# A change to a kernel

A Trainium2 kernel in raw Bass. Each change is traced through the code before it is run; then its result is given, and at the end why.

## The inputs

From the reference program:

~~~python
kernel_name = 'mk_adaln_d1_jaxref_r4_884b7f'
~~~

The reference program's inputs, by name, type and shape:

~~~text
L0_attn_x: float32 [2, 1024, 512]
L0_attn_Wq: float32 [512, 2048]
L0_attn_Wk: float32 [512, 512]
L0_attn_Wv: float32 [512, 512]
L0_attn_Wo: float32 [2048, 512]
L0_ffn_w_gate_up: float32 [4096, 512]
L0_ffn_w_proj: float32 [512, 2048]
L0_c: float32 [2, 512]
L0_wmod: float32 [512, 3072]
~~~

## The kernel

This version passes the check below. Parts that the changes do not touch are left out, as marked.

~~~python
from contextlib import ExitStack
import concourse.bass as bass
import numpy as np
from concourse import mybir
ALU = mybir.AluOpType
ACT = mybir.ActivationFunctionType
AX = mybir.AxisListType
F32 = mybir.dt.float32
F32R = mybir.dt.float32r
BF16 = mybir.dt.bfloat16
P = 128
B, S, E = 2, 1024, 512
T = B * S
H, KVH, D = 32, 8, 64
GQ = H // KVH
HID = 4 * E
QG = 64
CT = E // P
NCH = T // 512
# ... lines 20 to 24 left out
SHIFT, SCALE, GATE = (0, 3), (1, 4), (2, 5)
# ... lines 26 to 33 left out
class Chain:
    def __init__(self, eng, sem, base=0):
        self.eng, self.sem, self.base, self.n = eng, sem, base, 0
    def done(self, ins):
        self.n += 1
        return ins.then_inc(self.sem, 1)
    def wait(self):
        self.eng.wait_ge(self.sem, self.base + self.n)
    def step(self, ins):
        self.done(ins)
        self.wait()
def rsqrt_steps(link, dve, act_sqrt, var, tmp, out):
    act_sqrt()
    link(dve.reciprocal(out, tmp))
    link(dve.tensor_tensor(tmp, out, out, ALU.mult))
# ... lines 49 to 65 stand in the diff
        var = sb("var", [P, 4], F32)
        tmp = sb("tmp", [P, 4], F32)
        rstd = sb("rstd", [P, 4], F32)
# ... lines 69 to 141 stand in the diff
                chain.wait()
                dve.tensor_scalar(var[:], mv[:, :, 1], LN_EPS, None, ALU.add).then_inc(var_ready, 1)
            def normalise(n):
                def root():
                    dve.wait_ge(sqrt_done, n + 1)
                rsqrt_steps(chain.step, dve, root, var[:], tmp[:], rstd[:])
# ... lines 148 to 230 stand in the diff
NT = len(TILES)
PAIRS = 8
LAG = 2
P_RING = 3
S_BANK, T_BANK, O_BANK, X_BANK = 0, 4, 6, 7
ROWS = [(0, 0), (0, 1), (0, 2), (0, 3), (1, 0), (1, 1), (1, 2), (1, 3)]
ROW_AT = [0, 1, 3, 4, 5, 6, 6, 7]
ROW_BANK = [0, 2, 0, 2, 0, 1, 2, 3]
ROW_FREED = [3, 2, 2, 2, 2, 3, 3, 4]
RB = PAIRS * len(ROWS)
ROWS_BEFORE = 8
X_USES = [("kv", 1, 1, 1), ("v", 1, 0, 7), ("qx", 1, 0, 9), ("qx", 1, 1, 14), ("qy", 1, 0, 19), ("qy", 1, 1, 24),
          ("kv", 0, 0, 31), ("kv", 0, 1, 36), ("v", 0, 0, 42), ("qx", 0, 0, 44), ("qx", 0, 1, 49), ("qy", 0, 0, 54),
          ("qy", 0, 1, 59), ("kv", 1, 0, 68)]
X_HERE = 6
LAST_ROW = {("qx", 0): 39, ("qy", 0): 55, ("qx", 1): 7, ("qy", 1): 23}
X_BODY = len(X_USES)
DEN_COLS = 32
UNITS, UNIT_STEPS = 6, 12
UW = 512
# ... lines 251 to 256 stand in the diff
        self.upto = [sum(amounts[:n + 1]) for n in range(len(amounts))]
        self.early = self.per - sum(amounts[:here]) if here is not None else 0
    def await_(self, eng, g, n):
        n, more = n % len(self.upto), n // len(self.upto)
        value = g * self.per + (self.upto[n] + self.early + more * self.per)
        if not (isinstance(value, int) and value <= 0):
            eng.wait_ge(self.sem, value)
WN = GQ * D + 2 * D
def load_weights(sp, wq, wk, wv, w_raw, w_in, g):
    for w, at, n in ((wq, 0, GQ * D), (wk, GQ * D, D), (wv, GQ * D + D, D)):
# ... lines 267 to 278 stand in the diff
        rot_s = sb("rot_s", [P, 2, 512], F32)
        rot_x = sb("rot_x", [P, 2, 512], F32)
        q_hl = sb("q_hl", [P, GQ, S], F32R)
# ... lines 282 to 288 stand in the diff
        rd_all = sb("rd_all", [D, 2, 512], F32)
        negm = sb("negm", [P, len(ROWS)], F32)
# ... lines 291 to 296 left out
        w_hat = sb("w_hat", [P, UW], BF16)
        gsum = sb("gsum", [P, NG], F32)
# ... lines 299 to 306 stand in the diff
        o_shifted = [sem("o_shifted%d" % i) for i in range(2)]
        x_ready, x_used, vt_ready, khi_ready, k_ready, vhi_ready = [sem(n) for n in (
            "x_ready", "x_used", "vt_ready", "khi_ready", "k_ready", "vhi_ready")]
        swapped, rotated, qhi_ready, qlo_ready, q_placed = [[sem("%s%d" % (n, i)) for i in range(2)] for n in (
            "swapped", "rotated", "qhi_ready", "qlo_ready", "q_placed")]
        rd_ready, rd_flipped, rd_out = [sem(n) for n in ("rd_ready", "rd_flipped", "rd_out")]
        rd_in = [sem("rd_in%d" % i) for i in range(2)]
        wf_in, abs_ready, sign_ready, gsum_ready, gscale_ready, above_ready, picked, hat_ready, dif_ready, mag_ready, tern_ready, tern_out = [
            sem("t_" + n) for n in ("in", "abs", "sign", "gsum", "gscale", "above", "picked", "hat", "dif", "mag", "tern", "out")]
        block = ctx.enter_context(nc.Block())
# ... lines 317 to 322 left out
        uses_x, uses_done = [Events(s, [1] * X_BODY, X_HERE) for s in (x_ready, x_used)]
# ... lines 324 to 330 left out
        BUF = [[n for n, x in enumerate(X_USES) if x[0] != "v" and x[2] == buf] for buf in range(2)]
# ... lines 332 to 339 left out
        pairs_rd, pairs_flip = [Events(s, [1] * PAIRS, None) for s in (rd_ready, rd_flipped)]
        pairs_out = Events(rd_out, [64] * PAIRS, None)
        units_in, units_out = [Events(s, [16] * UNITS, None) for s in (wf_in, tern_out)]
        units_abs, units_sign, units_sum, units_scale, units_above, units_picked, units_hat, units_dif, units_mag, units_tern = [
# ... lines 344 to 350 stand in the diff
                self.g, self.low, self.high = g, low, high
            def holds(self, back, first, last):
                return first <= self.low - back and self.high - back <= last
            def rows(self, T, delay):
                out = []
                for r in range(RB):
                    at = r // 8 * 9 + ROW_AT[r % 8] + delay
# ... lines 358 to 382 left out
            def blocks(self, T, delay):
                out = []
                for n in range(2 * PAIRS):
                    end = 9 * (n // 2) + (8 if n % 2 else BIG[n // 2 % 4])
                    for back in range(2):
                        if end + delay - STEPS * back == T and self.holds(back, 0, KVH - 1):
# ... lines 389 to 395 stand in the diff
            for g in range(KVH):
                for T in range(STEPS):
                    step(Body(g, g, g), T)
# ... lines 399 to 432 left out
        def _(sp):
# ... lines 434 to 455 left out
            def save_den(g, n):
                pairs_flip.await_(sp, g, n)
                for b in range(P // DEN_COLS):
                    rows = slice(DEN_COLS * b, DEN_COLS * b + DEN_COLS)
                    sp.dma_start(rden_dram[n % 2, :, rows], rd_turned[rows.start:rows.start + len(ROWS), n % 2, :]).then_inc(rd_out, 16)
            def spread_den(g, n):
                if n % 2 == 0:
                    pairs_out.await_(sp, g, n // 2)
                row = rden_dram[n // 2 % 2, GQ * (n % 2):GQ * (n % 2) + GQ, :].rearrange("(o h) q -> o (h q)", o=1)
                blocks_s.await_(sp, g, n - 2)
                sp.dma_start(rd_all[:, n % 2, :], row.broadcast_to([D, GQ * P])).then_inc(rd_in[n % 2], 16)
            def step(body, T):
# ... lines 468 to 473 left out
                for k in range(2):
                    for g, n in body.pairs(T, 5 + 2 * k):
# ... lines 476 to 492 stand in the diff
                    kv_vt.await_(pe, g, KV.index((n - 1) % X_BODY) - (len(KV) if n == 0 else 0))
            def project(g, n, k):
                kind, unit, part, _ = X_USES[n]
                if k == 0:
                    if n == X_HERE:
                        splits_lo.await_(pe, g, 0)
                    await_x(g, n)
                at = GQ * D if kind == "kv" else part * P
# ... lines 501 to 513 left out
            def turn_values(g, n):
                for t in range(ST):
                    i = pe.transpose(ps[:, X_BANK, t * D:(t + 1) * D], rot_c[D:P, t // 4, t % 4 * P:t % 4 * P + P],
                                     ident[D:P, D:P])
                i.then_inc(x_ready, 1)
# ... lines 519 to 524 stand in the diff
                            kv_lo.await_(pe, g, KV.index(n))
                            kv_hi.await_(pe, g, KV.index(n))
# ... lines 527 to 535 left out
                for k0 in range(0, nk, 512):
                    n = min(512, nk - k0)
                    bank = S_BANK + ROW_BANK[k] + k0 // 512
                    pe.matmul(ps[:, bank, 0:n], q, k_hh[:, unit, k0:k0 + n], start=True, stop=False)
                    ins = pe.matmul(ps[:, bank, 0:n], q, k_l0[:, unit, k0:k0 + n], start=False, stop=(k0 + n < nk))
# ... lines 541 to 546 stand in the diff
                for h in range(GQ):
                    ins = pe.transpose(ps[:, T_BANK + T % 2, h * P:(h + 1) * P],
                                       p_32[:, parity, h, column * P:(column + 1) * P], ident[:])
# ... lines 550 to 555 stand in the diff
                if j == 0:
                    blocks_o.await_(pe, g, block_ - 1)
                tiles_lo.await_(pe, g, T)
# ... lines 559 to 565 stand in the diff
                    turn(g, t)
                for g, t in body.tile(T, LAG):
                    values(g, t)
                for g, n, k in body.uses(T, 1, CT - 1, kinds=("kv", "qx", "qy")):
                    project(g, n, k + 1)
                for g, n, _ in body.uses(T, 0, kinds=("v",)):
                    turn_values(g, n)
                for g, r in body.rows(T, 0):
                    scores(g, r)
                for g, n, k in body.uses(T, 0, kinds=("kv", "qx", "qy")):
                    project(g, n, 0)
            bodies(pe, step)
        @block.scalar
        def _(act):
# ... lines 580 to 586 left out
            def shift(g, n):
                blocks_o.await_(act, g, n)
                act.dma_start(o_low[:, n % 2, :], o_sb[D:P, n % 2, :]).then_inc(o_shifted[n % 2], 16)
# ... lines 590 to 593 left out
            def high(g, T):
                tiles_t.await_(act, g, T)
                tiles_pv.await_(act, g, T - P_RING)
# ... lines 597 to 602 stand in the diff
            def exponentials(g, r):
# ... lines 604 to 606 left out
                s = ps[:, S_BANK:S_BANK + 4, :].rearrange("p b c -> p (b c)")[:, ROW_BANK[k] * 512:ROW_BANK[k] * 512 + nk]
# ... lines 608 to 620 stand in the diff
                    await_buffer(act, g, n)
                    act.copy(rot_c[D:P, buf, :], ps[D:P, X_BANK, :]).then_inc(vt_ready, 1)
                for g, n, _ in body.uses(T, 1, kinds=("v",)):
                    unit = X_USES[n][1]
                    uses_x.await_(act, g, n)
                    tiles_pv.await_(act, g, (36 if unit == 0 else 0) - 1)
                    act.copy(v_hl[:, unit, :, 0:D],
                             ps[:, X_BANK, :].rearrange("p (t d) -> p t d", d=D)).then_inc(vhi_ready, 1)
# ... lines 629 to 636 left out
                for g, n, _ in body.uses(T, 8, kinds=("kv",)):
                    _, unit, part, _ = X_USES[n]
# ... lines 639 to 656 left out
            bodies(act, step)
# ... lines 658 to 664 stand in the diff
                                  ALU.subtract).then_inc(plo_ready, 1)
            def maximum(g, r):
                _, _, i, _, _, k = row_of(r)
# ... lines 668 to 671 left out
            def rotary_products(g, n):
                kind, unit, part, _ = X_USES[n]
                buf = buf_of(n)
                uses_x.await_(dve, g, n)
                rows = D if kind == "kv" else P
# ... lines 677 to 680 left out
                else:
                    out = [r[:, buf, :].rearrange("p (q c) -> p q c", q=2) for r in (rot_c, rot_s)]
                    src = ps[:, X_BANK, :].rearrange("p (q c) -> p q c", q=2)
# ... lines 684 to 690 stand in the diff
                for g, n, _ in body.uses(T, 1, kinds=("v",)):
                    unit = X_USES[n][1]
                    v_high.await_(dve, g, V.index(n))
                    dve.tensor_tensor(v_hl[:, unit, :, D:P], ps[:, X_BANK, :].rearrange("p (t d) -> p t d", d=D),
                                      v_hl[:, unit, :, 0:D].bitcast(F32), ALU.subtract).then_inc(x_used, 1)
                for g, r in body.rows(T, 1):
                    maximum(g, r)
                for g, t in body.tile(T, 0):
# ... lines 699 to 704 stand in the diff
                    pairs_out.await_(dve, g, n - 2)
                    dve.transpose(rd_turned[:, n % 2, :], rd[:, n % 2, :]).then_inc(rd_flipped, 1)
                for g, u in body.units(T, 4):
                    units_abs.await_(dve, g, u)
                    dve.tensor_reduce(gsum[:], w_abs[:].rearrange("p (g e) -> p g e", e=QG), AX.X,
                                      ALU.add).then_inc(gsum_ready, 1)
                for g, u in body.units(T, 5):
                    units_sum.await_(dve, g, u)
                    dve.tensor_scalar(gscale[:], gsum[:], 1.0 / QG, 1e-8, ALU.mult, ALU.max).then_inc(gscale_ready, 1)
# ... lines 714 to 773 left out
HT = HALF // P
# ... lines 775 to 784 left out
        sb = lambda n, s, d: ctx.enter_context(nc.sbuf_tensor(n, s, d))
        sem = lambda n: ctx.enter_context(nc.semaphore(n))
# ... lines 787 to 789 left out
        xt = sb("xt_c", [P, 2, HT, E], F32)
# ... lines 791 to 794 left out
        ps = ctx.enter_context(nc.psum_tensor("ps_c", [P, 2, HT, 512], F32))
# ... lines 796 to 798 left out
        tern_in, ga_in, x_in = [[sem("c_%s%d" % (n, i)) for i in range(2)] for n in ("tern_in", "ga_in", "x_in")]
        o_in = [sem("c_o_in%d" % i) for i in range(O_RING)]
        turned, tern_out, id_ready = [sem("c_" + n) for n in ("turned", "tern_out", "id")]
        block = ctx.enter_context(nc.Block())
# ... lines 803 to 861 left out
            def turn(n, first, unit):
                pe.wait_ge(tern_in[unit % 2], n * (16 * TERNS // 2) + 16 * (unit // 2 + 1))
                if not (first and unit < 2):
                    pe.wait_ge(tern_out, n * TERNS + (unit - 1))
                for j in range(8):
                    i = pe.transpose(ps_t[:, unit % 2, j * P:(j + 1) * P], w_tern[:, unit % 2, j * P:(j + 1) * P], ident_b[:])
                i.then_inc(turned, 1)
# ... lines 869 to 925 left out
        def _(pool):
            pool.memset(free[:], 0.0).then_inc(x2_out[1], 16)
# ... lines 928 to 960 left out
class Rows:
    LN_LINKS = 8 + 5
    def __init__(self, nc, ctx):
        sb = lambda n, s: ctx.enter_context(nc.sbuf_tensor(n, s, F32))
        sem = lambda n: ctx.enter_context(nc.semaphore("d_" + n))
        self.x2, self.xn, self.sums = sb("x2_d", [P, 2, 4, E]), sb("xn_d", [P, 4, E]), sb("x2_c", [P, 2, HT, E])
        self.bst, self.mv = sb("bst_d", [P, 4, 6]), sb("mv_d", [P, 4, 2])
        self.var, self.tmp, self.rstd = [sb(n + "_d", [P, 2, 4]) for n in ("var", "tmp", "rstd")]
        self.x2_in = [sem("x2_in0"), sem("x2_in1")]
        self.link, self.var_ready, self.sqrt_done, self.xn_ready = [sem(n) for n in ("link_ln", "var", "sqrt", "xn")]
# ... lines 971 to 975 left out
    def statistics(self, dve, n, parity, between=None):
        chain = Chain(dve, self.link, n * self.LN_LINKS)
        dve.wait_ge(self.x2_in[parity], self.loads(n, parity))
        for t in range(4):
            chain.done(dve.bn_stats(self.bst[:, t, :], self.x2[:, parity, t, :]))
        chain.wait()
        if between is not None:
            between()
        for t in range(4):
            chain.done(dve.bn_aggr(self.mv[:, t, :], self.bst[:, t, :]))
        chain.wait()
        dve.tensor_scalar(self.var[:, 0], self.mv[:, :, 1], LN_EPS, None, ALU.add).then_inc(self.var_ready, 1)
    def root(self, act, n):
        act.wait_ge(self.var_ready, n + 1)
        act.activation(self.tmp[:, 0], self.var[:, 0], ACT.Sqrt).then_inc(self.sqrt_done, 1)
    def normalise(self, dve, n, parity):
        chain = Chain(dve, self.link, n * self.LN_LINKS + 8)
        rsqrt_steps(chain.step, dve, lambda: dve.wait_ge(self.sqrt_done, n + 1), self.var[:, 0], self.tmp[:, 0], self.rstd[:, 0])
        for t in range(4):
            i = dve.tensor_scalar(self.xn[:, t, :], self.x2[:, parity, t, :], self.mv[:, t, 0:1], self.rstd[:, 0, t:t + 1],
                                  ALU.subtract, ALU.mult)
        i.then_inc(self.xn_ready, 1)
def load_output_weights(sp, wo, wo_raw, wo_in, i):
    sp.dma_start(wo_raw[:, i % 2], wo[2 * i * P:2 * (i + 1) * P, :].rearrange("(k p) n -> p k n", p=P)).then_inc(wo_in[i % 2], 16)
def feed_forward(nc, x2_dram, gates_dram, out, ident, modT, gu_bf, wp_bf, gu_f, wp_f, rows, x2_out):
    with ExitStack() as ctx:
        sb = lambda n, s, d: ctx.enter_context(nc.sbuf_tensor(n, s, d))
        sem = lambda n: ctx.enter_context(nc.semaphore(n))
# ... lines 1004 to 1009 left out
        x2, xn, var, tmp, rstd, xn_ready = rows.x2, rows.xn, rows.var, rows.tmp, rows.rstd, rows.xn_ready
# ... lines 1011 to 1024 left out
        ps = ctx.enter_context(nc.psum_tensor("ps_d", [P, 8, 512], F32))
        Y_BANK, G_BANK = 0, 4
# ... lines 1027 to 1033 left out
        block = ctx.enter_context(nc.Block())
# ... lines 1035 to 1116 left out
        def modulate(act, n):
            act.wait_ge(tr_done, n + 1)
            act.wait_ge(mod_picked, n + 1)
            for k in range(CT):
                act.activation(xn[:, k, :], ps[:, G_BANK + k, :], ACT.Identity,
                               bias=modc[:, 0, k:k + 1], scale=modc[:, 1, k:k + 1]).then_inc(h32_ready, 1)
# ... lines 1123 to 1159 left out
        def _(pool):
            pool.memset(ones[:], 1.0).then_inc(one_ready, 1)
            pool.memset(free[:], 0.0).then_inc(out_done, 16)
            def body(n, parity, first, last):
                for m in range(MT):
                    pool.wait_ge(a_ready, n * MT + (m + 1))
                    if m == 0:
                        if not first:
                            pool.wait_ge(ssq_turned, n)
                        pool.tensor_tensor(ssq[:], a_32[:, 0, :], a_32[:, 0, :], ALU.mult).then_inc(ssq_ready, 1)
                    else:
                        pool.wait_ge(ssq_ready, n * MT + m)
                        pool.tensor_tensor(sq[:], a_32[:, m % 2, :], a_32[:, m % 2, :], ALU.mult).then_inc(sq_ready, 1)
                        pool.wait_ge(sq_ready, n * (MT - 1) + m)
                        pool.tensor_tensor(ssq[:], ssq[:], sq[:], ALU.add).then_inc(ssq_ready, 1)
            chunks(pool, body)
        @block.vector
        def _(dve):
            RMS_LINKS = 5
            def pick_mod(n):
                dve.tensor_copy(modc[:].unsqueeze(1), mod_n[:, bass.ds(n, 1)]).then_inc(mod_picked, 1)
            def statistics(n, parity):
                def between():
                    dve.wait_ge(h32_ready, CT * n)
                    pick_mod(n)
                rows.statistics(dve, n, parity, between)
            def split(n, parity, k):
                dve.wait_ge(h32_ready, n * CT + (k + 1))
                dve.tensor_copy(h_hi[:, parity, k, :], xn[:, k, :]).then_inc(h_split, 1)
                dve.wait_ge(h_split, n * CT + (k + 1))
                dve.tensor_tensor(h_lo[:, parity, k, :], xn[:, k, :], h_hi[:, parity, k, :].bitcast(F32), ALU.subtract).then_inc(h_ready, 1)
# ... lines 1191 to 1214 left out
                def low(m):
                    dve.wait_ge(ahi_ready, n * MT + (m + 1))
                    dve.tensor_tensor(a_lo[:, m % 2, :], a_32[:, m % 2, :], a_hi[:, m % 2, :].bitcast(F32),
                                      ALU.subtract).then_inc(alo_ready, 1)
# ... lines 1219 to 1250 left out
def transformer_block(nc, x, wq, wk, wv, wo, w_gu, w_p, c, wmod, cos_in, sin_in, mask_in, ident_in, out):
    rows = x.rearrange("b s e -> (b s) e")
    out_rows = out.rearrange("b s e -> (b s) e")
    dram = lambda n, s, d: nc.dram_tensor(n, s, d).ap()
    gates_dram = dram("gates", (2, NCH, E), F32)
    attention_out = dram("attention_out", (P + H * D, T), F32)
    ot_dram = attention_out[P:, :]
    rden_dram = dram("reciprocals", (2, len(ROWS), P), F32)
    ternary = dram("ternary", (P + 2 * HID, E), BF16)
    tern_gu = ternary[P:, :]
    tern_p = dram("ternary_down", (P + E, HID), BF16)[P:, :]
    x2_dram = dram("residual", (D + T, E), F32)[D:, :]
    with ExitStack() as outer:
        ident = outer.enter_context(nc.sbuf_tensor("ident", [P, P], F32))
        modT = outer.enter_context(nc.sbuf_tensor("modT", [P, 4, CT, B], F32))
        wo_raw = outer.enter_context(nc.sbuf_tensor("wo_raw", [P, 2, 2, E], F32))
        o_sb = outer.enter_context(nc.sbuf_tensor("o_sb", [P, 2, 512], F32))
        wo_in, o_out, x2_out = [[outer.enter_context(nc.semaphore("%s%d" % (n, i))) for i in range(2)] for n in (
            "c_wo_in", "b_o_out", "c_x2_out")]
        def load_first_weights(sp):
            for i in range(2):
                load_output_weights(sp, wo, wo_raw, wo_in, i)
        with ExitStack() as ctx:
            hT_hi = ctx.enter_context(nc.sbuf_tensor("hT_hi", [P, CT, T], F32R))
            hT_lo = ctx.enter_context(nc.sbuf_tensor("hT_lo", [P, CT, T], F32R))
            w_raw = ctx.enter_context(nc.sbuf_tensor("w_raw", [P, CT, WN], F32))
# ... lines 1277 to 1290 stand in the diff
            wo_lo = sb("wo_lo", [P, KT, E], F32R)
            gu_b = sb("gu_b", [P, CT * 2 * HID], BF16)
# ... lines 1293 to 1309 left out
    arrays.update(in_cos=cos, in_sin=sin, in_mask=np.where(k > q, np.float32(NEG), np.float32(0)).astype(np.float32),
                  in_identity=np.eye(P, dtype=np.float32))
# ... lines 1312 to 1317 left out
~~~

## The check

Each version is built for the chip and then run in the instruction-level simulator with its race detector on. The run must end, and the outputs must be finite and agree with the reference within bounds. A version can fail by a data race, a semaphore race, a deadlock, NaN or inf, wrong values, a read of memory that it has not written, or a refusal by the build. The simulator fills memory that was never written with NaN and refuses most reads of bytes that still belong to an earlier tile.

## Change 1, to the kernel above

~~~diff
--- before.py
+++ after.py
@@ -49,17 +49,40 @@
     link(dve.tensor_tensor(tmp, tmp, var, ALU.mult))
     link(dve.tensor_scalar(tmp, tmp, -0.5, 1.5, ALU.mult, ALU.add))
     link(dve.tensor_tensor(out, out, tmp, ALU.mult))
-def prologue(nc, x, c, wmod, ident_in, gates_dram, ident, modT, hT_hi, hT_lo, prefetch):
+class Vectors:
+    def __init__(self, nc, ctx, p_32):
+        sem = lambda n: ctx.enter_context(nc.semaphore("a_" + n))
+        self.cs = ctx.enter_context(nc.sbuf_tensor("cs", [P, B * CT], F32))
+        self.late = p_32[:].rearrange("p a h c -> p (a h c)")[:, 0:CT * 4 * E].rearrange("p (k v e) -> p k v e", k=CT, v=4)
+        self.late_in, self.late_done, self.late_rows, self.late_turned, self.modT_late = [sem(n) for n in (
+            "late_in", "late_mm", "late_rows", "late_turned", "modT_late")]
+        self.gate_copied, self.gate_link, self.gates_done, self.gates_out = [sem(n) for n in ("gcopied", "glink", "gates", "gout")]
+    def product(self, pe, out, wm, v):
+        for kc in range(CT):
+            i = pe.matmul(out, self.cs[:].rearrange("p (b k) -> p k b", b=B)[:, kc, :], wm[:, kc, v, :],
+                          start=(kc == 0), stop=(kc == CT - 1))
+        return i
+    def turn(self, pe, bank, row, ident):
+        for k in range(CT):
+            i = pe.transpose(bank[:, k * B:(k + 1) * B], row[:, k * P:(k + 1) * P], ident[0:B, 0:B])
+        return i
+def split_weights(act, w_raw, w_hi, k_scaled, whi_ready, scaled, before=None):
+    k_cols = w_raw[:, :, GQ * D:GQ * D + D]
+    act.activation(k_cols, k_cols, ACT.Copy, scale=D ** -0.5).then_inc(k_scaled, 1)
+    act.wait_ge(k_scaled, scaled)
+    if before is not None:
+        before()
+    act.copy(w_hi[:], w_raw[:]).then_inc(whi_ready, 1)
+def prologue(nc, x, c, wmod, ident_in, ident, modT, hT_hi, hT_lo, vectors, load_first, load_tables, w_in, w_raw, w_hi, w_lo,
+             k_scaled, whi_ready, w_ready):
     with ExitStack() as ctx:
         sb = lambda n, s, d: ctx.enter_context(nc.sbuf_tensor(n, s, d))
         sem = lambda n: ctx.enter_context(nc.semaphore(n))
         c_rows = sb("c_rows", [B * CT, P], F32)
         cs_rows = sb("cs_rows", [B * CT, P], F32)
-        cs = sb("cs", [P, B * CT], F32)
-        wm = sb("wm", [P, CT, 6, E], F32)
-        graw = sb("graw", [B, 2, E], F32)
-        gsgn = sb("gsgn", [B, 2, E], F32)
-        xt = sb("xt", [P, 2, 4, E], F32)
+        wm = sb("wm", [P, CT, 2, E], F32)
+        m_rows = sb("m_rows", [B, 2, E], F32)
+        xt = sb("xt", [P, NCH, 4, E], F32)
         xn = sb("xn", [P, 2, 4, E], F32)
         bst = sb("bst", [P, 4, 6], F32)
         mv = sb("mv", [P, 4, 2], F32)
@@ -69,73 +92,94 @@
         h32 = sb("h32", [P, CT, 512], F32)
         ps = ctx.enter_context(nc.psum_tensor("ps_a", [P, 8, 512], F32))
         H_RING, MOD_BANK, C_BANK = 6, 6, 7
-        LAYERS = [(SHIFT[n], SCALE[n]) for n in range(2)]
+        ROOT_AT = (0, 0, 1)
+        cs = vectors.cs
         c_in, id_in = sem("a_c_in"), sem("a_id_in")
-        x_in = [sem("a_x_in0"), sem("a_x_in1")]
+        x_in = [sem("a_x_in%d" % n) for n in range(NCH)]
         wm_in = [sem("a_wm_in0"), sem("a_wm_in1")]
-        gate_in = sem("a_gate_in")
         silu_done, c_turned, cs_ready = sem("a_silu"), sem("a_cT"), sem("a_cs")
-        mod_done, gates_mm, modT_done, gates_done, gates_out = (
-            sem("a_mod"), sem("a_gmm"), sem("a_modT"), sem("a_gates"), sem("a_gout"))
-        graw_copied = sem("a_graw")
+        mod_done, row_ready, mod_turned, modT_done = sem("a_mod"), sem("a_row"), sem("a_modturned"), sem("a_modT")
         link_dve, var_ready, sqrt_done = sem("a_link"), sem("a_var"), sem("a_sqrt")
-        xn_ready, tr_done, h_ready, split_done = sem("a_xn"), sem("a_tr"), sem("a_h"), sem("a_split")
+        xn_ready, tr_done, h_ready, h32_done, split_done = sem("a_xn"), sem("a_tr"), sem("a_h"), sem("a_h32"), sem("a_split")
         block = ctx.enter_context(nc.Block())
-        def modulate(act, n):
+        def cols_of(n):
+            return slice(512 * n, 512 * n + 512)
+        def mod_of(n, k):
             b = n * B // NCH
-            cols = slice(512 * n, 512 * n + 512)
-            if n == 0:
-                act.wait_ge(modT_done, 2)
-            for k in range(CT):
-                act.wait_ge(tr_done, CT * n + k + 1)
-                if n:
-                    act.wait_ge(split_done, CT * (n - 1) + k + 1)
-                bias, scale = modT[:, 0, k, b:b + 1], modT[:, 1, k, b:b + 1]
-                h = ps[:, (CT * n + k) % H_RING, :]
-                act.activation(h32[:, k, :], h, ACT.Identity, bias=bias, scale=scale)
-                act.activation(hT_hi[:, k, cols], h, ACT.Identity, bias=bias, scale=scale).then_inc(h_ready, 1)
+            return modT[:, 0, k, b:b + 1], modT[:, 1, k, b:b + 1]
+        def low(eng, n, k, done):
+            return eng.tensor_tensor(hT_lo[:, k, cols_of(n)], h32[:, k, :], hT_hi[:, k, cols_of(n)].bitcast(F32),
+                                     ALU.subtract).then_inc(done, 1)
         @block.sync
         def _(sp):
             sp.dma_start(c_rows[:], c.rearrange("b (k p) -> (b k) p", p=P)).then_inc(c_in, 16)
             sp.dma_start(ident[:], ident_in).then_inc(id_in, 16)
             wm_v = wmod.rearrange("(k p) (v e) -> p k v e", p=P, e=E)
             def load_x(n):
-                if n >= 2:
-                    sp.wait_ge(xn_ready, n - 1)
-                sp.dma_start(xt[:, n % 2], x[n * 512:(n + 1) * 512, :].rearrange("(t p) e -> p t e", p=P)).then_inc(x_in[n % 2], 16)
-            def load_mod(places, done):
-                for place in places:
-                    sp.dma_start(wm[:, :, place, :], wm_v[:, :, place, :]).then_inc(done, 16)
-            load_mod(LAYERS[0], wm_in[0])
+                sp.dma_start(xt[:, n], x[n * 512:(n + 1) * 512, :].rearrange("(t p) e -> p t e", p=P)).then_inc(x_in[n], 16)
+            sp.dma_start(wm[:, :, 0, :], wm_v[:, :, SHIFT[0], :]).then_inc(wm_in[0], 16)
             load_x(0)
-            load_x(1)
-            load_mod(LAYERS[1], wm_in[1])
-            load_mod(GATE, gate_in)
-            load_x(2)
-            load_x(3)
-            prefetch(sp)
-            sp.wait_ge(gates_done, 1)
-            for v in range(2):
-                for n in range(NCH):
-                    sp.dma_start(gates_dram[v, n:n + 1, :], graw[n * B // NCH:n * B // NCH + 1, v, :]).then_inc(gates_out, 16)
-            sp.wait_ge(gates_out, 16 * 2 * NCH)
+            sp.dma_start(wm[:, :, 1, :], wm_v[:, :, SCALE[0], :]).then_inc(wm_in[1], 16)
+            load_first(sp)
+            for n in range(1, NCH):
+                load_x(n)
+            load_tables(sp)
+            for v, place in enumerate((SHIFT[1], SCALE[1], GATE[0], GATE[1])):
+                sp.dma_start(vectors.late[:, :, v, :], wm_v[:, :, place, :]).then_inc(vectors.late_in, 16)
         @block.scalar
         def _(act):
+            def root(n):
+                act.wait_ge(var_ready, n + 1)
+                act.activation(tmp[:], var[:], ACT.Sqrt).then_inc(sqrt_done, 1)
+            def mod_row(v):
+                act.wait_ge(mod_done, v + 1)
+                act.copy(m_rows[:, v, :], ps[0:B, MOD_BANK + v, :]).then_inc(row_ready, 1)
+            def mod_columns(v):
+                act.wait_ge(mod_turned, v + 1)
+                act.activation(modT[:, v].rearrange("p k b -> p (k b)"), ps[:, MOD_BANK + v, 0:CT * B], ACT.Identity,
+                               bias=float(v)).then_inc(modT_done, 1)
+            def modulate(n, k):
+                act.wait_ge(tr_done, CT * n + k + 1)
+                shift, scale = mod_of(n, k)
+                h = ps[:, (CT * n + k) % H_RING, :]
+                if n < NCH - 1:
+                    if n:
+                        act.wait_ge(split_done, CT * (n - 1) + k + 1)
+                    act.activation(h32[:, k, :], h, ACT.Identity, bias=shift, scale=scale)
+                act.activation(hT_hi[:, k, cols_of(n)], h, ACT.Identity, bias=shift, scale=scale).then_inc(h_ready, 1)
             act.wait_ge(c_in, 16)
             act.activation(cs_rows[:], c_rows[:], ACT.Silu).then_inc(silu_done, 1)
+            mod_row(0)
+            root(0)
+            act.wait_ge(w_in, 48)
+            split_weights(act, w_raw, w_hi, k_scaled, whi_ready, 1)
+            mod_row(1)
+            mod_columns(0)
+            mod_columns(1)
+            act.wait_ge(modT_done, 2)
             for n in range(NCH):
-                act.wait_ge(var_ready, n + 1)
-                act.activation(tmp[:], var[:], ACT.Sqrt).then_inc(sqrt_done, 1)
-                if n:
-                    modulate(act, n - 1)
-            modulate(act, NCH - 1)
+                for k in range(CT):
+                    modulate(n, k)
+                    if n < NCH - 1 and k == ROOT_AT[n]:
+                        root(n + 1)
+        @block.gpsimd
+        def _(pool):
+            pool.wait_ge(whi_ready, 1)
+            pool.tensor_tensor(w_lo[:], w_raw[:], w_hi[:].bitcast(F32), ALU.subtract).then_inc(w_ready, 1)
+            for n in range(NCH - 1):
+                for k in range(CT):
+                    pool.wait_ge(h_ready, CT * n + k + 1)
+                    low(pool, n, k, split_done)
+            for k in range(0, CT, 2):
+                pool.wait_ge(h32_done, k + 1)
+                low(pool, NCH - 1, k, split_done)
         @block.vector
         def _(dve):
             chain = Chain(dve, link_dve)
             def statistics(n):
-                dve.wait_ge(x_in[n % 2], 16 * (n // 2 + 1))
+                dve.wait_ge(x_in[n], 16)
                 for t in range(4):
-                    chain.done(dve.bn_stats(bst[:, t, :], xt[:, n % 2, t, :]))
+                    chain.done(dve.bn_stats(bst[:, t, :], xt[:, n, t, :]))
                 chain.wait()
                 for t in range(4):
                     chain.done(dve.bn_aggr(mv[:, t, :], bst[:, t, :]))
@@ -148,83 +192,49 @@
                 if n >= 2:
                     dve.wait_ge(tr_done, CT * (n - 1))
                 for t in range(4):
-                    i = dve.tensor_scalar(xn[:, n % 2, t, :], xt[:, n % 2, t, :], mv[:, t, 0:1], rstd[:, t:t + 1],
+                    i = dve.tensor_scalar(xn[:, n % 2, t, :], xt[:, n, t, :], mv[:, t, 0:1], rstd[:, t:t + 1],
                                           ALU.subtract, ALU.mult)
                 i.then_inc(xn_ready, 1)
-            def split(n):
-                cols = slice(512 * n, 512 * n + 512)
-                for k in range(CT):
-                    dve.wait_ge(h_ready, CT * n + k + 1)
-                    dve.tensor_tensor(hT_lo[:, k, cols], h32[:, k, :], hT_hi[:, k, cols].bitcast(F32),
-                                      ALU.subtract).then_inc(split_done, 1)
-            def mod_vectors(layer):
-                m = ps[:, MOD_BANK, 0:2 * CT * B].rearrange("p (v k b) -> p v k b", v=2, k=CT)
-                dve.wait_ge(mod_done, layer + 1)
-                dve.tensor_copy(modT[:, 2 * layer], m[:, 0]).then_inc(modT_done, 1)
-                dve.tensor_scalar(modT[:, 2 * layer + 1], m[:, 1], 1.0, None, ALU.add).then_inc(modT_done, 1)
+            def last_h(k):
+                n = NCH - 1
+                dve.wait_ge(split_done, CT * (n - 1) + k + 1)
+                dve.wait_ge(h_ready, CT * n + k + 1)
+                shift, scale = mod_of(n, k)
+                dve.tensor_scalar(h32[:, k, :], ps[:, (CT * n + k) % H_RING, :], scale, shift, ALU.mult, ALU.add).then_inc(h32_done, 1)
             dve.wait_ge(c_turned, 1)
             dve.tensor_copy(cs[:], ps[:, C_BANK, 0:B * CT]).then_inc(cs_ready, 1)
-            statistics(0)
-            normalise(0)
-            statistics(1)
-            mod_vectors(0)
-            normalise(1)
-            split(0)
-            statistics(2)
-            normalise(2)
-            split(1)
-            mod_vectors(1)
-            statistics(3)
-            normalise(3)
-            split(2)
-            split(3)
-            dve.wait_ge(gates_mm, 2)
-            dve.tensor_copy(graw[:], ps[0:B, 6:8, :]).then_inc(graw_copied, 1)
-            dve.wait_ge(graw_copied, 1)
-            chain.step(dve.tensor_scalar(gsgn[:], graw[:], 0.0, 2.0, ALU.is_ge, ALU.mult))
-            chain.step(dve.tensor_scalar(gsgn[:], gsgn[:], -1.0, None, ALU.add))
-            chain.step(dve.tensor_tensor(graw[:], graw[:], gsgn[:], ALU.mult))
-            dve.scalar_tensor_tensor(out=graw[:], in0=graw[:], scalar=0.25, in1=gsgn[:], op0=ALU.max,
-                                     op1=ALU.mult).then_inc(gates_done, 1)
+            for n in range(NCH):
+                statistics(n)
+                normalise(n)
+            for k in range(CT):
+                last_h(k)
+                if k % 2:
+                    dve.wait_ge(h32_done, k + 1)
+                    low(dve, NCH - 1, k, link_dve)
         @block.tensor
         def _(pe):
-            def transposes(n):
-                pe.wait_ge(xn_ready, n + 1)
-                for k in range(CT):
-                    if CT * n + k >= H_RING:
-                        pe.wait_ge(h_ready, CT * n + k - H_RING + 1)
-                    for t in range(4):
-                        i = pe.transpose(ps[:, (CT * n + k) % H_RING, t * P:(t + 1) * P], xn[:, n % 2, t, k * P:(k + 1) * P], ident[:])
-                    i.then_inc(tr_done, 1)
-            def mod_products(layer):
-                pe.wait_ge(wm_in[layer], 32)
-                for v, place in enumerate(LAYERS[layer]):
-                    for k in range(CT):
-                        col = (v * CT + k) * B
-                        for kc in range(CT):
-                            i = pe.matmul(ps[:, MOD_BANK, col:col + B], wm[:, kc, place, k * P:(k + 1) * P],
-                                          cs[:].rearrange("p (b k) -> p k b", b=B)[:, kc, :], start=(kc == 0), stop=(kc == CT - 1))
-                i.then_inc(mod_done, 1)
-            def gate_product(v):
-                pe.wait_ge(gate_in, 32)
-                for kc in range(CT):
-                    i = pe.matmul(ps[0:B, 6 + v, :], cs[:].rearrange("p (b k) -> p k b", b=B)[:, kc, :], wm[:, kc, GATE[v], :],
-                                  start=(kc == 0), stop=(kc == CT - 1))
-                i.then_inc(gates_mm, 1)
+            def transposes(n, k):
+                if k == 0:
+                    pe.wait_ge(xn_ready, n + 1)
+                if CT * n + k >= H_RING:
+                    pe.wait_ge(h_ready, CT * n + k - H_RING + 1)
+                for t in range(4):
+                    i = pe.transpose(ps[:, (CT * n + k) % H_RING, t * P:(t + 1) * P], xn[:, n % 2, t, k * P:(k + 1) * P], ident[:])
+                i.then_inc(tr_done, 1)
             pe.wait_ge(id_in, 16)
             pe.wait_ge(silu_done, 1)
             pe.transpose(ps[:, C_BANK, 0:B * CT], cs_rows[:], ident[0:B * CT, 0:B * CT]).then_inc(c_turned, 1)
             pe.wait_ge(cs_ready, 1)
-            mod_products(0)
-            transposes(0)
-            transposes(1)
-            pe.wait_ge(modT_done, 2)
-            mod_products(1)
-            transposes(2)
-            pe.wait_ge(modT_done, 4)
-            gate_product(0)
-            transposes(3)
-            gate_product(1)
+            for v in range(2):
+                pe.wait_ge(wm_in[v], 16)
+                vectors.product(pe, ps[0:B, MOD_BANK + v, :], wm, v).then_inc(mod_done, 1)
+            transposes(0, 0)
+            for v in range(2):
+                pe.wait_ge(row_ready, v + 1)
+                vectors.turn(pe, ps[:, MOD_BANK + v, :], m_rows[:, v, :], ident).then_inc(mod_turned, 1)
+            for n in range(NCH):
+                for k in range(1 if n == 0 else 0, CT):
+                    transposes(n, k)
 STEPS = 72
 BIG = [7, 6, 5, 4]
 TILES = [(p, i, j) for p in range(4) for i in (BIG[p], 7 - BIG[p]) for j in range(i + 1)]
@@ -251,6 +261,8 @@
 NG = UW // QG
 START = 28
 W_HIGH, W_LOW, W_LOAD, WO_LOAD = 28, 29, 2, 4
+LATE_AT, LATE_TURN = (35, 41, 53, 58), 48
+GATE_STEPS, GATE_STORE = 59, 66
 class Events:
     def __init__(self, sem, amounts, here):
         self.sem, self.per = sem, sum(amounts)
@@ -267,12 +279,11 @@
         src = w.rearrange("(k p) (g n) -> g p k n", p=P, g=KVH)
         sp.dma_start(w_raw[:, :, at:at + n], src[bass.ds(g, 1)].rearrange("g p k n -> (g p) k n")).then_inc(w_in, 16)
 def attention(nc, wq, wk, wv, w_gu, w_p, consts_in, w_in, w_raw, cos, sin, mask, ident, hT_hi, hT_lo, ot_dram, rden_dram,
-              tern_gu, tern_p, o_sb, o_out, load_first_weights):
+              tern_gu, tern_p, o_sb, o_out, load_first_weights,
+              w_hi, w_lo, p_32, k_scaled, whi_ready, w_ready, vectors, modT, gates_dram):
     with ExitStack() as ctx:
         sb = lambda n, s, d: ctx.enter_context(nc.sbuf_tensor(n, s, d))
         sem = lambda n: ctx.enter_context(nc.semaphore("b_" + n))
-        w_hi = sb("w_hi", [P, CT, WN], F32R)
-        w_lo = sb("w_lo", [P, CT, WN], F32R)
         ident_b = sb("ident_b16", [P, P], BF16)
         mask_b = sb("mask_b16", [P, P], BF16)
         rot_c = sb("rot_c", [P, 2, 512], F32)
@@ -282,7 +293,6 @@
         k_hh = sb("k_hh", [P, B, S], F32R)
         k_l0 = sb("k_l0", [P, B, S], F32R)
         v_hl = sb("v_hl", [P, B, ST, P], F32R)
-        p_32 = sb("p_32", [P, 2, GQ, 9 * P], F32)
         p_hi = sb("p_hi", [P, P_RING, 512], F32R)
         p_lo = sb("p_lo", [P, P_RING, 512], F32R)
         o_low = sb("o_low", [D, 2, 512], F32)
@@ -299,8 +309,7 @@
         gscale = sb("gscale", [P, NG], BF16)
         above = sb("above", [P, NG], F32)
         ps = ctx.enter_context(nc.psum_tensor("ps_b", [P, 8, 512], F32))
-        consts_ready, pads_ready, k_scaled, whi_ready, w_ready = [sem(n) for n in (
-            "consts_ready", "pads_ready", "k_scaled", "whi_ready", "w_ready")]
+        consts_ready, pads_ready = [sem(n) for n in ("consts_ready", "pads_ready")]
         s_ready, max_ready, p_ready, t_ready, phi_ready, plo_ready, pv_done = [sem(n) for n in (
             "s_ready", "max_ready", "p_ready", "t_ready", "phi_ready", "plo_ready", "pv_done")]
         o_copied, o_added, o_scaled = sem("o_copied"), sem("o_added"), sem("o_scaled")
@@ -344,7 +353,7 @@
             Events(s, [1] * UNITS, None) for s in (abs_ready, sign_ready, gsum_ready, gscale_ready, above_ready, picked, hat_ready,
                                                    dif_ready, mag_ready, tern_ready)]
         splits_in = Events(w_in, [48], 0)
-        splits_scaled, splits_hi, splits_lo = [Events(s, [1], 0) for s in (k_scaled, whi_ready, w_ready)]
+        splits_hi, splits_lo = [Events(s, [1], 0) for s in (whi_ready, w_ready)]
         half = [slice(0, D), slice(D, P)]
         class Body:
             def __init__(self, g, low, high):
@@ -389,7 +398,9 @@
                             out.append((self.g - back if back else self.g, n))
                 return out
             def split(self, T, at):
-                return T == at and self.holds(0, -1, KVH - 2)
+                return T == at and self.holds(0, 0, KVH - 2)
+            def before(self, T, at):
+                return T == at and self.g < 0
         def bodies(eng, step):
             for T in range(START, STEPS):
                 step(Body(-1, -1, -1), T)
@@ -476,17 +487,22 @@
                         spread_den(g, 2 * n + k)
                 for g, n in body.blocks(T, LAG + 5):
                     store(g, n)
+                if body.before(T, GATE_STORE):
+                    sp.wait_ge(vectors.gates_done, 1)
+                    for v in range(2):
+                        for n in range(NCH):
+                            b = n * B // NCH
+                            sp.dma_start(gates_dram[v, n:n + 1, :], o_sb[b:b + 1, v, :]).then_inc(vectors.gates_out, 16)
                 if T == WO_LOAD and body.holds(0, KVH - 1, KVH - 1):
                     load_first_weights(sp)
                 if T == W_LOAD and body.holds(0, 0, KVH - 2):
                     sp.wait_ge(w_ready, body.g + 1)
                     load_weights(sp, wq, wk, wv, w_raw, w_in, body.g + 1)
             bodies(sp, step)
+            sp.wait_ge(vectors.gates_out, 16 * 2 * NCH)
             sp.wait_ge(tern_out, 16 * UNITS * KVH)
         @block.tensor
         def _(pe):
-            pe.wait_ge(consts_ready, 2)
-            pe.wait_ge(pads_ready, 2)
             def await_x(g, n):
                 uses_done.await_(pe, g, n - 1)
                 if X_USES[n - 1][0] == "kv":
@@ -519,6 +535,9 @@
             def scores(g, r):
                 unit, _, i, h, _, k = row_of(r)
                 first = (r // 8 + 1) % 4
+                if g < 0 and r == RB - 8:
+                    pe.wait_ge(consts_ready, 2)
+                    pe.wait_ge(pads_ready, 1)
                 if k == 0 and first == 0:
                     for n in ([7, 9, 10] if unit == 0 else [0, 2, 3]):
                         if X_USES[n][0] == "kv":
@@ -541,6 +560,8 @@
                 pe.matmul(ps[:, bank, n - P:n], mask_b[:], ident_b[:], start=False, stop=True).then_inc(s_ready, 1)
             def turn(g, T):
                 unit, parity, i, j, column, block_ = tile_of(T)
+                if g == 0 and T == 0:
+                    pe.wait_ge(vectors.gate_copied, 1)
                 if j == 0:
                     rows_p.await_(pe, g, 8 * (T // 9) - 8 + (3 if i >= 4 else 7))
                 tiles_lo.await_(pe, g, T - 2)
@@ -550,6 +571,8 @@
                 ins.then_inc(t_ready, 1)
             def values(g, T):
                 unit, parity, i, j, column, block_ = tile_of(T)
+                if g == 0 and T == 0:
+                    pe.wait_ge(vectors.modT_late, 2)
                 if T % NT == 0:
                     n = V[1] if unit == 0 else V[0]
                     uses_done.await_(pe, g, n - (X_BODY if unit == 0 else 0))
@@ -559,7 +582,20 @@
                 pe.matmul(ps[:, O_BANK, :], v_hl[:, unit, j, :], p_hi[:, T % P_RING, :], start=(j == 0), stop=False)
                 pe.matmul(ps[:, O_BANK, :], v_hl[:, unit, j, :], p_lo[:, T % P_RING, :], start=False,
                           stop=(j == i)).then_inc(pv_done, 1)
+            def late_product(v):
+                if v == 0:
+                    pe.wait_ge(vectors.late_in, 64)
+                if v >= 2:
+                    pe.wait_ge(vectors.late_rows, v - 1)
+                vectors.product(pe, ps[0:B, T_BANK + v % 2, :], vectors.late, v).then_inc(vectors.late_done, 1)
             def step(body, T):
+                for v in range(4):
+                    if body.before(T, LATE_AT[v]):
+                        late_product(v)
+                if body.before(T, LATE_TURN):
+                    for v in range(2):
+                        pe.wait_ge(vectors.late_rows, v + 1)
+                        vectors.turn(pe, ps[:, O_BANK, v * CT * B:(v + 1) * CT * B], rd_all[0:B, v, :], ident).then_inc(vectors.late_turned, 1)
                 for g, n, _ in body.uses(T, 0, kinds=("v",)):
                     await_x(g, n)
                 for g, t in body.tile(T, 0):
@@ -597,6 +633,8 @@
                 act.copy(p_hi[:, T % P_RING, :], ps[:, T_BANK + T % 2, :]).then_inc(phi_ready, 1)
             def copy_out(g, n):
                 pair, small = divmod(n, 2)
+                if g == 0 and n == 0:
+                    act.wait_ge(vectors.gates_out, 16 * 2 * NCH)
                 tiles_pv.await_(act, g, 9 * pair + (8 if small else BIG[pair % 4]))
                 blocks_out[n % 2].await_(act, g, n // 2 - 1)
                 act.copy(o_sb[:, n % 2, :], ps[:, O_BANK, :]).then_inc(o_copied, 1)
@@ -608,13 +646,18 @@
                 act.activation(p_32[:, parity, h, column * P:column * P + nk], s, ACT.Exp, bias=negm[:, k:k + 1], scale=1.0,
                                accum_out=den[:, parity, k:k + 1]).then_inc(p_ready, 1)
             def step(body, T):
+                for v in range(2):
+                    if body.before(T, LATE_AT[v] + 1):
+                        act.wait_ge(vectors.late_done, v + 1)
+                        act.copy(rd_all[0:B, v, :], ps[0:B, T_BANK + v, :]).then_inc(vectors.late_rows, 1)
+                if body.before(T, LATE_TURN + 1):
+                    for v in range(2):
+                        act.wait_ge(vectors.late_turned, v + 1)
+                        act.activation(modT[:, 2 + v].rearrange("p k b -> p (k b)"), ps[:, O_BANK, v * CT * B:(v + 1) * CT * B],
+                                       ACT.Identity, bias=float(v)).then_inc(vectors.modT_late, 1)
                 if body.split(T, W_HIGH):
                     splits_in.await_(act, body.g, 0)
-                    k_cols = w_raw[:, :, GQ * D:GQ * D + D]
-                    act.activation(k_cols, k_cols, ACT.Copy, scale=D ** -0.5).then_inc(k_scaled, 1)
-                    splits_scaled.await_(act, body.g, 0)
-                    uses_x.await_(act, body.g, X_HERE - 1)
-                    act.copy(w_hi[:], w_raw[:]).then_inc(whi_ready, 1)
+                    split_weights(act, w_raw, w_hi, k_scaled, whi_ready, body.g + 2, lambda: uses_x.await_(act, body.g, X_HERE - 1))
                 for g, n, _ in body.uses(T, 4, kinds=("kv",)):
                     buf = buf_of(n)
                     uses_x.await_(act, g, n)
@@ -658,7 +701,6 @@
         @block.vector
         def _(dve):
             dve.wait_ge(consts_in, 48)
-            dve.wait_ge(pads_ready, 2)
             def low(g, T):
                 tiles_hi.await_(dve, g, T)
                 dve.tensor_tensor(p_lo[:, T % P_RING, :], ps[:, T_BANK + T % 2, :], p_hi[:, T % P_RING, :].bitcast(F32),
@@ -684,7 +726,25 @@
                     by = [quarters(t[:], kind) for t in (cos, sin)]
                 dve.tensor_tensor(out[0], src, by[0], ALU.mult)
                 dve.tensor_tensor(out[1], src, by[1], ALU.mult).then_inc(x_used, 1)
+            graw, gsgn, gate_chain = o_sb[0:B], o_low[0:B], Chain(dve, vectors.gate_link)
+            def gate_step(n):
+                if n == 0:
+                    dve.wait_ge(vectors.late_done, 4)
+                    dve.tensor_copy(graw, ps[0:B, T_BANK:T_BANK + 2, :]).then_inc(vectors.gate_copied, 1)
+                    dve.wait_ge(vectors.gate_copied, 1)
+                elif n == 1:
+                    gate_chain.step(dve.tensor_scalar(gsgn, graw, 0.0, 2.0, ALU.is_ge, ALU.mult))
+                elif n == 2:
+                    gate_chain.step(dve.tensor_scalar(gsgn, gsgn, -1.0, None, ALU.add))
+                elif n == 3:
+                    gate_chain.step(dve.tensor_tensor(graw, graw, gsgn, ALU.mult))
+                else:
+                    dve.scalar_tensor_tensor(out=graw, in0=graw, scalar=0.25, in1=gsgn, op0=ALU.max,
+                                             op1=ALU.mult).then_inc(vectors.gates_done, 1)
             def step(body, T):
+                for n in range(5):
+                    if body.before(T, GATE_STEPS + n):
+                        gate_step(n)
                 for g, n, _ in body.uses(T, 4, kinds=("kv", "qx", "qy")):
                     await_buffer(dve, g, n)
                     rotary_products(g, n)
@@ -699,6 +759,8 @@
                     low(g, t)
                 for g, n in body.pairs(T, 0):
                     rows_p.await_(dve, g, 8 * n - 1)
+                    if g == 0 and n == 0:
+                        dve.wait_ge(pads_ready, 2)
                     dve.reciprocal(rd[:, n % 2, 0:len(ROWS)], den[:, n % 2, :]).then_inc(rd_ready, 1)
                 for g, n in body.pairs(T, 1):
                     pairs_rd.await_(dve, g, n)
@@ -1277,14 +1339,22 @@
             cos = ctx.enter_context(nc.sbuf_tensor("cos", [P, S], F32))
             sin = ctx.enter_context(nc.sbuf_tensor("sin", [P, S], F32))
             mask = ctx.enter_context(nc.sbuf_tensor("mask", [P, P], F32))
-            consts_in, w_in = ctx.enter_context(nc.semaphore("b_consts_in")), ctx.enter_context(nc.semaphore("b_w_in"))
-            def prefetch(sp):
+            w_hi = ctx.enter_context(nc.sbuf_tensor("w_hi", [P, CT, WN], F32R))
+            w_lo = ctx.enter_context(nc.sbuf_tensor("w_lo", [P, CT, WN], F32R))
+            p_32 = ctx.enter_context(nc.sbuf_tensor("p_32", [P, 2, GQ, 9 * P], F32))
+            consts_in, w_in, k_scaled, whi_ready, w_ready = [ctx.enter_context(nc.semaphore("b_" + n)) for n in (
+                "consts_in", "w_in", "k_scaled", "whi_ready", "w_ready")]
+            vectors = Vectors(nc, ctx, p_32)
+            def load_first(sp):
                 load_weights(sp, wq, wk, wv, w_raw, w_in, 0)
+            def load_tables(sp):
                 for dst, src in ((cos, cos_in), (sin, sin_in), (mask, mask_in)):
                     sp.dma_start(dst[:], src).then_inc(consts_in, 16)
-            prologue(nc, rows, c, wmod, ident_in, gates_dram, ident, modT, hT_hi, hT_lo, prefetch)
+            prologue(nc, rows, c, wmod, ident_in, ident, modT, hT_hi, hT_lo, vectors, load_first, load_tables, w_in, w_raw, w_hi, w_lo,
+                     k_scaled, whi_ready, w_ready)
             attention(nc, wq, wk, wv, w_gu, w_p, consts_in, w_in, w_raw, cos, sin, mask, ident, hT_hi, hT_lo, ot_dram,
-                      rden_dram, tern_gu, tern_p, o_sb, o_out, load_first_weights)
+                      rden_dram, tern_gu, tern_p, o_sb, o_out, load_first_weights,
+                      w_hi, w_lo, p_32, k_scaled, whi_ready, w_ready, vectors, modT, gates_dram)
         ffn_rows = Rows(nc, outer)
         with ExitStack() as ctx:
             sb = lambda n, s, d: ctx.enter_context(nc.sbuf_tensor(n, s, d))
~~~

### Trace

1. Hunks in order.
 - `Vectors`: `cs`, view `late` over `p_32`, nine semaphores, `product`, `turn`; `split_weights`.
 - Prologue: `wm` shrinks to two vectors, `xt` grows to four chunks, new `m_rows`; mod rows use banks 6 and 7; gpsimd takes most of the low parts; the gate work leaves.
 - Constants: `LATE_AT=(35,41,53,58)`, `LATE_TURN=48`, `GATE_STEPS=59`, `GATE_STORE=66`.
 - Attention: `w_hi`, `w_lo`, `p_32` and three semaphores move outward; `split` starts at g=0; sync stores gates from `o_sb`; tensor, scalar and vector run late products in banks 4, 5, 6 with `rd_all`, `o_sb`, `o_low`; the `pads_ready` and `consts_ready` waits move.
 - Caller: allocations and `load_first`/`load_tables`.

2. Space in the prologue. Outer: hT 65536, w_raw 6144, cos/sin 8192, mask 512, w_hi/w_lo 12288, p_32 36864, wo_raw 8192, o_sb 4096, ident 512, modT 128, cs 32: 142496 bytes. Prologue: rows 1024, wm 16384, m_rows 4096, xt 32768, xn 16384, small tiles 176, h32 8192: 79024. Total 221520. The Trainium skill gives 224 KiB active (229376), about 208 KiB with the descriptor reserve. Already in the passing attention, the larger printed tensors come to 142464 + rot 12288 + q_hl 16384 + k/v 24576 + p_hi/p_lo 12288 + o_low/rd_all 8192 = 216192, above 208 KiB, before `w_hat`, the other small printed tiles and the unprinted tiles. So this build does not stop at 208 KiB. The new total lies under 229376; the exact limit is not printed, and a small risk remains.

3. Prologue mod path. `wm_in[v]` reaches 16 from one DMA each. `product` writes `ps[0:B, 6+v, :]`, 512 fp32, one bank. Bank 7 is also `C_BANK`; its reader ends before `cs_ready`, on which tensor waits. `turn(v)` waits `row_ready >= v+1`, so scalar has left bank 6+v. `mod_columns(0)` reads bank 6 while `turn(1)` writes bank 7: different banks. Columns are k*B+b, matching `modT` flattened as `(k b)`; bias 1.0 reproduces the removed `+1`.

4. Can the prologue stall? Scalar: `mod_row(0)` needs the first product, then `root(0)` needs `var_ready` 1, then `w_in` 48 from three loads. Tensor's `transposes(0,0)` needs `xn_ready` 1, thus `root(0)`, which needs only product 0. `root(1)` follows `modulate(0,0)` (`tr_done` 1), `root(2)` follows `modulate(1,0)`, `root(3)` follows `modulate(2,1)`; each needs only an earlier normalise. No cycle.

5. The low parts. For n=0..2, gpsimd waits `h_ready` 4n+k+1 and increments `split_done` to 12; scalar rewrites `h32[k]` after `split_done` 4(n-1)+k+1. For n=3, `last_h(0)` waits `split_done` 9 and `h_ready` 13, so scalar has finished reading bank 12%6=0 before vector reads it. k=3 waits 12 and 16, bank 3. No transposes follow index 15. Gpsimd takes k=0,2 after `h32_done` 1 and 3; vector takes 1,3 after 2 and 4. All gpsimd operands are in SBUF. `normalise(2)` waits `tr_done` 4, enough for xn slot 0; xt slots are never reused.

6. Weight counts. The prologue leaves `w_in`=48, `k_scaled`=`whi_ready`=`w_ready`=1. With `here=0`, `early` is 1, so `splits_lo.await_(g=-1)` asks for 1, and g=0 asks for 2. `split` is false for g=-1. Body 0 loads at T=2 after `w_ready` 1 and scales to `k_scaled` 2 = g+2. The counts agree.

7. Does `late` meet the exponentials in `p_32`? It covers 8192 of 9216 floats; four DMAs give `late_in` 64, which tensor awaits. The first row of the opening body is r=56 at T = 7*9+0 = 63; the last product is at T=58 on the same tensor queue. The Trainium skill (TensorE page) states matmuls complete in program order, so the `s_ready` behind the exponential covers those reads.

8. Banks 4 and 5. Products 0 and 1 fill them; scalar copies at T=36 and 42. Products 2 and 3 wait `late_rows` 1 and 2. Vector's copy waits `late_done` 4, and `turn` for g=0, T=0 waits `gate_copied` 1. Gate steps are linked by `gate_chain`; `gates_done` precedes the DMAs, and `copy_out(0,0)` waits `gates_out` 128 before writing `o_sb`. `o_low` is overwritten only after that copy. `rd_all` is refilled after reciprocals whose scores follow the T=48 turn. These close.

9. `pads_ready >= 1` before the first scores instead of 2: the incrementing lines are left out, so which memset comes first cannot be checked. The full 2 is awaited before the first reciprocal.

10. Bank 6, `O_BANK`. Tensor at T=48 runs `for v in range(2)`: wait `late_rows >= v+1`, then `turn` into `ps[:, O_BANK, v*8:(v+1)*8]`, increment `late_turned`. Scalar at T=49 runs `act.wait_ge(vectors.late_turned, v + 1)` and an activation reading the same slice. For v=0 scalar waits for 1, which the last transpose of v=0 gives. Can tensor then be writing v=1? Its only wait is `late_rows >= 2`, already met by scalar's copy at T=42. The four v=1 transposes write columns 8..15 of bank 6 on 128 partitions, while scalar reads columns 0..7 of bank 6 on 128 partitions.

11. Does disjointness save it? The bytes are disjoint, but the Trainium skill (PSUM page) says different engines on one bank and quadrant at once collide even at disjoint columns, and that guarding must go by bank. Nothing makes tensor's v=1 turn wait for scalar's v=0 read (`modT_late` is awaited only in `values` of body 0), nor scalar's first read wait for `late_turned` 2. Step 3's twin pair is on banks 6 and 7, so the safe arrangement is missing only here.

12. Weighing. Counts, values and progress close; the space limit and `pads_ready` stay as small unknowns. The unordered pair on bank 6 follows directly from printed lines and is met in the opening body, though whether the accesses overlap depends on when scalar reaches T=49. The forecast is a PSUM bank conflict between the v=1 transposes and scalar's v=0 read.

Verdict before the run: it fails with a data race (chance of passing: 37 in 100).

### Result

The version failed with a data race.

~~~text
PsumBankConflict: PSUM bank conflict (core 0): Activation READ(ps_b) and the earlier PE WRITE(ps_b) both use PSUM bank 6, partitions 0-31, and nothing orders them: the earlier instruction is PE instruction #141 and engine Activation is only synchronized with PE instructions through #137.
Prior Instruction I-2173 :  PE Matmult out=[dt.float32@ps_b_set+3086:[[4096, 128], [1, 2]]] in=[dt.float32@ident_set:[[128, 2], [1, 2]], dt.float32@rd_all_set+896:[[1024, 2], [1, 128]]] start_tensor_calc=True stop_tensor_calc=True is_transpose=True tile_size=(32, 128) tile_position=(0, 0)  update:S[a_late_turned]++1
Current Instruction I-11122 : ACT Activation wait:S[a_late_turned]>=1 out=[dt.float32@modT_set+16:[[32, 128], [1, 8]]] in=[dt.float32@ps_b_set+3072:[[4096, 128], [1, 8]], 0, 1, 0] func=ActivationFunctionType.Identity  update:S[a_modT_late]++1
~~~

## Trying a fix

Steps 10 and 11 found this fault. `ps_b_set+3086` and `rd_all_set+896` identify PE #141 as the last v=1 transpose; Activation, reading bank 6 from 3072, is ordered only through #137. Scalar must await both increments before its first read.

~~~diff
--- before.py
+++ after.py
@@ -653,5 +653,5 @@
                 if body.before(T, LATE_TURN + 1):
                     for v in range(2):
-                        act.wait_ge(vectors.late_turned, v + 1)
+                        act.wait_ge(vectors.late_turned, 2)
                         act.activation(modT[:, 2 + v].rearrange("p k b -> p (k b)"), ps[:, O_BANK, v * CT * B:(v + 1) * CT * B],
                                        ACT.Identity, bias=float(v)).then_inc(vectors.modT_late, 1)
~~~

Count 2 on `late_turned` places all eight bank 6 transposes before either scalar read. The turns need only `late_rows` 2, which scalar gives at T=42, so no cycle arises; `values` still awaits `modT_late` 2 before reusing the bank. No space or total count changes. Remaining risk is a second fault hidden by the first, chiefly the reduced `pads_ready` wait, whose producing lines are not printed; passing still looks likely. Chance of passing: 82 in 100.

The patched version passed the check.

The patched version passed, which confirms that scalar's wait for 2 orders both reads. It cures the fault: the wait is a real order between the engines. It gives up only the v=0 read beside the v=1 transposes, an overlap that the bank rule forbids. No other printed place needs the mend. The check also accepts the `pads_ready` wait, with its producers still unprinted. The patched version was not run on a chip.

## Why change 1 failed

The deciding rule is the one that step 11 takes from the PSUM page: accesses of two engines to one bank and quadrant must be kept apart, disjoint columns included. A chip would be harmed if the two overlapped: the page measures the collision error and mostly wrong data for the reader. Before the change, the prologue handed over both vectors of a layer in `MOD_BANK` with one `mod_done` increment, after the last matmul.

The trace in hindsight. The forecast was right. Step 10 decided it, with the `late_rows` wait already met before the second turn, and step 11 supplied the bank rule. Step 4 says too much with "each needs only an earlier normalise": for n=1 and n=2, `modulate` also waits for `split_done`, which gpsimd gives after an earlier `h_ready`, so its finding of no cycle stands. The byte sums recount to 142496, 79024, 221520 and 216192. The patched version keeps the allocations, so the space doubt of step 2 closes for the build. It also keeps `pads_ready >= 1`, which step 9 left open because the incrementing lines are left out; the check accepts it, but what those increments follow, and in which order, is still not printed.

To carry over. When a change lets two engines access one PSUM bank, check that every pair of their accesses to one quadrant of it is ordered, disjoint columns included. If one engine fills several column ranges and signals after each, either the reader's first access waits for the last write, or each later write waits for the reads before it.
